# A change to a kernel

A Trainium2 kernel in raw Bass. Each change is traced through the code before it is run; then its result is given, and at the end why.

## The inputs

From the reference program:

~~~python
kernel_name = 'mk_conv_seq_d4_conv_nchw384_r2_b30434'
~~~

The reference program's inputs, by name, type and shape:

~~~text
x: float32 [2, 192, 112, 112]
L0_conv_qkv_w: float32 [192, 576]
L0_conv_proj_w: float32 [192, 192]
L0_conv_proj_b: float32 [192]
L0_conv_ln1_g: float32 [192]
L0_conv_ln1_b: float32 [192]
L0_conv_ln2_g: float32 [192]
L0_conv_ln2_b: float32 [192]
L0_conv_fc1_w: float32 [192, 768]
L0_conv_fc1_b: float32 [768]
L0_conv_fc2_w: float32 [768, 192]
L0_conv_fc2_b: float32 [192]
L1_conv_fusion_w: float32 [192, 384]
L1_conv_fusion_b: float32 [192]
L1_conv_ln_w: float32 [192]
L1_conv_ln_b: float32 [192]
L2_conv_dw_w: float32 [192, 1, 7, 7]
L2_conv_dw_b: float32 [192]
L2_conv_ln_w: float32 [192]
L2_conv_ln_b: float32 [192]
L2_conv_w1: float32 [192, 768]
L2_conv_b1: float32 [768]
L2_conv_grn_gamma: float32 [768]
L2_conv_grn_beta: float32 [768]
L2_conv_w2: float32 [768, 192]
L2_conv_b2: float32 [192]
L3_conv_w_lk: float32 [192, 1, 13, 13]
L3_conv_w_b0: float32 [192, 1, 5, 5]
L3_conv_w_b1: float32 [192, 1, 7, 7]
L3_conv_w_b2: float32 [192, 1, 7, 7]
L3_conv_w_b3: float32 [192, 1, 3, 3]
L3_conv_w_b4: float32 [192, 1, 3, 3]
L3_conv_w_b5: float32 [192, 1, 3, 3]
L3_conv_bn_gamma: float32 [7, 192]
L3_conv_bn_beta: float32 [7, 192]
L3_conv_bn_mean: float32 [7, 192]
L3_conv_bn_var: float32 [7, 192]
~~~

## The kernel

This version passes the check below. Parts that the changes do not touch are left out, as marked.

~~~python
import concourse.bass as bass
from concourse import mybir
from contextlib import ExitStack
F32 = mybir.dt.float32
F32R = mybir.dt.float32r
ALU = mybir.AluOpType
ACT = mybir.ActivationFunctionType
AX = mybir.AxisListType
C = 192
KC = 2
CH = C // KC
HID = 4 * C
MC = HID // 128
IMG, BY, BX = 2, 14, 7
HW = 112
PER = BY * BX
NB = IMG * PER
NP = NB // 2
NS = IMG * BY
NH, HD = 8, 24
ROW = HW * 8
KW = 13
GP = 40
GROWS = 32
GSZ = GROWS * GP
GRUN = 24 * GP
# ... lines 27 to 30 left out
class Step:
    def __init__(self, g, j, unroll):
        self.g, self.j, self.unroll = g, j, unroll
    def ahead(self, k):
        return Step(self.g, self.j + k, self.unroll)
    def blocks(self):
        return [Step(self.g, 2 * self.j + i, 2 * self.unroll) for i in range(2)]
    def back(self, lag):
        return Step(self.g, self.j - lag, self.unroll)
    @property
    def n(self):
        return self.g * self.unroll + self.j
    def upto(self, k):
        return min(self.n + k, NB) if self.fixed else self.n + k
    @property
    def fixed(self):
        return isinstance(self.g, int)
    def reached(self, k):
        return not self.fixed or self.n >= k
    def inside(self, count):
# ... lines 51 to 56 stand in the diff
    assert (count - head) % unroll == 0
    for j in range(head):
        body(Step(0, j, unroll))
    with eng.Fori(0, (count - head) // unroll) as g:
        for j in range(unroll):
            body(Step(g, head + j, unroll))
    for j in range(count, count + lag):
        body(Step(0, j, unroll))
def at_hand(eng, value):
    return value if isinstance(value, int) else eng.snap(eng.to_reg(value))
def view(ap, dims, shift=0):
    return bass.AP(ap.tensor, ap.offset + shift, [list(ap.ap[0])] + [list(d) for d in dims])
def at(ap, i):
    return ap[:, bass.ds(i, 1)].rearrange("p o c -> p (o c)")
def as_f32(ap):
    return ap.bitcast(F32)
def product(nc, out, lhs, rhs, chunks):
    for c in range(chunks):
# ... lines 75 to 77 left out
        last = nc.tensor.matmul(out, ll, rh, start=False, stop=(c == chunks - 1))
    return last
class Scope:
    def __init__(self, nc, tag, stack):
        self.nc, self.tag, self.stack = nc, tag, stack
    def sb(self, name, shape, dtype=F32):
        return self.stack.enter_context(self.nc.sbuf_tensor(f"{self.tag}_{name}", shape, dtype))
    def parts(self, name, shape):
        return self.sb(name + "_hi", shape, F32R), self.sb(name + "_lo", shape, F32R)
    def sem(self, name):
        return self.nc.alloc_semaphore(f"{self.tag}_{name}")
    def sems(self, name, n):
        return [self.sem(f"{name}{i}") for i in range(n)]
def prepare(nc, a, d, stack):
# ... lines 92 to 100 left out
    half = s.sb("half", [CH, KC, 7])
    shift = s.sb("shift", [CH, KC, 7])
    bias = s.sb("bias", [CH, KC])
    zrow = s.sb("zrow", [CH, KC, HW])
    padded = [[s.sb(f"pad{i}{h}", [CH, KC, GSZ]) for h in range(2)] for i in range(2)]
    loaded, var_ok, inv_ok, zeroed, built, biased, stored, chain, cleared = (
        s.sem(x) for x in ("loaded", "var_ok", "inv_ok", "zeroed", "built", "biased", "stored", "chain", "cleared"))
    nload = len(taps) + 1 + 4
    with nc.Block() as block:
        @block.sync
        def _(sp):
# ... lines 112 to 125 left out
            sp.dma_start(d["bias"].rearrange("(k p) -> p k", k=KC), bias[:, :]).then_inc(stored, 16)
            sp.wait_ge(stored, 16 * (2 * IMG + 4 + 1))
        @block.gpsimd
        def _(pool):
            nc.gpsimd.memset(zrow[:, :, :], 0.0).then_inc(zeroed, 1)
            nc.gpsimd.memset(half[:, :, :], -0.5).then_inc(cleared, 1)
            for i in range(2):
                for h in range(2):
                    nc.gpsimd.memset(padded[i][h][:, :, :], 0.0).then_inc(cleared, 1)
            pool.wait_ge(loaded, 16 * nload)
            nc.gpsimd.tensor_scalar(bn[:, 3], bn[:, 3], 1e-5, None, ALU.add).then_inc(var_ok, 1)
            pool.wait_ge(var_ok, 1)
            pool.wait_ge(cleared, 1)
            nc.gpsimd.tensor_tensor(inv[:, :, :], bn[:, 3], half[:, :, :], ALU.pow).then_inc(inv_ok, 1)
        @block.vector
        def _(dve):
            done = [0]
            def then(ins):
                done[0] += 1
                ins.then_inc(chain, 1)
                dve.wait_ge(chain, done[0])
            dve.wait_ge(loaded, 16 * nload)
            dve.wait_ge(inv_ok, 1)
            dve.wait_ge(cleared, 5)
            then(nc.vector.tensor_tensor(inv[:, :, :], inv[:, :, :], bn[:, 0], ALU.mult))
            then(nc.vector.tensor_tensor(shift[:, :, :], inv[:, :, :], bn[:, 2], ALU.mult))
            then(nc.vector.tensor_tensor(shift[:, :, :], bn[:, 1], shift[:, :, :], ALU.subtract))
            nc.vector.reduce_sum(bias[:, :], shift[:, :, :], AX.X).then_inc(biased, 1)
            for k in range(KC):
                then(nc.vector.tensor_scalar(merged[:, k], wt[0][:, k], inv[:, k, 0:1], None, ALU.mult))
                for j in range(1, 7):
                    lo, st = KW // 2 - side[j] // 2 * dilation[j], dilation[j]
                    sub = merged[:, k, lo:KW - lo:st, lo:KW - lo:st]
                    then(nc.vector.scalar_tensor_tensor(sub, wt[j][:, k], inv[:, k, j:j + 1], sub, ALU.mult, ALU.add))
            for i, (src, side_i) in enumerate(((w7, 7), (merged, KW))):
                off = (KW - side_i) // 2
                for h in range(2):
                    for k in range(KC):
                        rows = padded[i][h][:, k, :].rearrange("p (r g) -> p r g", g=GP)[:, GR0 + off:GR0 + off + side_i]
                        then(nc.vector.tensor_copy(rows[:, :, GC0[h] + off:GC0[h] + off + side_i], src[:, k]))
                        if h:
# ... lines 167 to 294 stand in the diff
                    o4 = psPV.rearrange("p (h e c) -> p h e c", h=4, e=2)
                    nc.vector.reciprocal(ri[:, b.buf(2), :].rearrange("p (h e o) -> p h e o", e=2, o=1), o4[:, :, :, HD:HD + 1]).then_inc(q["recip"], 1)
                    dve.wait_ge(q["recip"], b.n + 1)
                    if b.reached(2):
                        dve.wait_ge(q["ot"], b.n - 1)
# ... lines 300 to 426 stand in the diff
                b = t.back(6)
                if b.inside(NB):
                    pe.wait_ge(q["probs"], b.n + 1)
# ... lines 430 to 437 stand in the diff
    def __init__(self, nc, s, X, PS, eps, ring):
        self.nc, self.X, self.eps, self.ring = nc, X, eps, ring
        self.w1 = s.parts("w1", [CH, KC, HID])
        self.b1 = s.sb("b1", [128, MC])
        self.gb = s.sb("gb", [CH, 2, KC])
        self.ident = s.sb("ident", [128, 128])
        self.st = s.sb("st", [128, ring, 6])
        self.mv = s.sb("mv", [128, ring, 2])
        self.ve = s.sb("ve", [128, ring])
        self.rs = s.sb("rs", [128, ring])
        self.small = s.sb("small", [128, 2])
        self.xn = s.sb("xn", [128, 2, C])
        self.h = s.parts("h", [CH, 2, KC * 2, 128])
        self.psU = [PS[:, i, :] for i in range(self.BANKS)]
        self.psT = PS[0:CH, 3, :]
        self.psB = PS[:, 4, 0:MC]
        self.q = {x: s.sem(x) for x in ("ready", "loaded", "w1_ready", "shift", "scaled", "high", "stats", "aggr", "var_ok", "rstd",
                                        "xn_ready", "xt", "h_high", "h_ready", "up", "gelu")}
    def load(self, eng, raw, w, b, g, shift):
        for dst, src in ((raw, w.rearrange("(k p) n -> p k n", k=KC)), (self.b1[:, :], b.rearrange("(m p) -> p m", m=MC)),
                         (self.gb[:, 0, :], g.rearrange("(k p) -> p k", k=KC)), (self.gb[:, 1, :], shift.rearrange("(k p) -> p k", k=KC))):
            eng.dma_start(dst, src).then_inc(self.q["loaded"], 16)
    def constants(self, pool):
        self.nc.gpsimd.memset(self.small[:, 0:1], self.eps).then_inc(self.q["ready"], 1)
        self.nc.gpsimd.memset(self.small[:, 1:2], -0.5).then_inc(self.q["ready"], 1)
        self.nc.gpsimd.memset(self.ident[:, :], 0.0).then_inc(self.q["ready"], 1)
        pool.wait_ge(self.q["ready"], 3)
        self.nc.gpsimd.affine_select(out=self.ident[:, :], in_=self.ident[:, :], compare_op=ALU.not_equal, fill=1.0, base=0,
                                     pattern=[[-1, 128]], channel_multiplier=1).then_inc(self.q["ready"], 1)
        pool.wait_ge(self.q["ready"], 4)
    def shift_bias(self, pe, raw):
        pe.wait_ge(self.q["loaded"], 16 * 4)
# ... lines 470 to 474 left out
        pe.wait_ge(self.q["ready"], 4)
        pe.wait_ge(self.q["w1_ready"], 2)
    def weights(self, dve, raw):
        nc, q = self.nc, self.q
        dve.wait_ge(q["shift"], 1)
        nc.vector.tensor_tensor(self.b1[:, :], self.b1[:, :], self.psB, ALU.add).then_inc(q["w1_ready"], 1)
# ... lines 481 to 487 left out
    def stats(self, dve, b):
        nc, q = self.nc, self.q
        nc.vector.bn_stats(out=self.st[:, b.buf(self.ring), :], in_=at(self.X, b.n)).then_inc(q["stats"], 1)
        reached = at_hand(dve, b.n + 1)
# ... lines 492 to 494 left out
    def rstd(self, pool, b):
# ... lines 496 to 498 left out
        nc.gpsimd.tensor_tensor(self.ve[:, one], self.mv[:, b.buf(self.ring), 1:2], self.small[:, 0:1], ALU.add).then_inc(q["var_ok"], 1)
# ... lines 500 to 502 left out
        nc.gpsimd.tensor_tensor(self.rs[:, one], self.ve[:, one], self.small[:, 1:2], ALU.pow).then_inc(q["rstd"], 1)
# ... lines 504 to 512 left out
    def transpose(self, pe, pair):
        nc, q = self.nc, self.q
        pe.wait_ge(q["xn_ready"], pair.n * 2 + 2)
        if pair.reached(1):
            pe.wait_ge(q["h_ready"], pair.n)
        for k in range(KC):
            for i in range(2):
                at_ = (2 * k + i) * 128
                last = nc.tensor.transpose(self.psT[:, at_:at_ + 128], self.xn[:, i, k * CH:(k + 1) * CH], self.ident[:, :])
        last.then_inc(q["xt"], 1)
# ... lines 523 to 529 left out
    def high(self, act, pair, swapped=False):
# ... lines 531 to 534 left out
        for dst, src in self.pieces(self.h[0], pair, swapped):
            last = nc.scalar.activation(dst, src, ACT.Identity)
        last.then_inc(q["h_high"], 1)
    def low(self, dve, pair, swapped=False):
        nc, q = self.nc, self.q
        dve.wait_ge(q["h_high"], pair.n + 1)
        for (dst, src), (high, _) in zip(self.pieces(self.h[1], pair, swapped), self.pieces(as_f32(self.h[0][:, :, :, :]), pair, swapped)):
# ... lines 542 to 562 left out
def mlp(nc, a, d, X, PS, stack):
# ... lines 564 to 576 left out
    U, HEAD, LAG = 14, 14, 5
    with nc.Block() as block:
# ... lines 579 to 637 left out
        def _(act):
            act.wait_ge(n.q["w1_ready"], 2)
            def body(t):
# ... lines 641 to 644 left out
                if p.inside(NP):
                    act.wait_ge(q["x1t"], p.n + 1)
                    for i, b in enumerate(p.blocks()):
                        if b.reached(2 * BX) and b.buf(BX) == 0:
                            act.wait_ge(stored[b.buf(2 * BX) // BX], b.turn(2 * BX) * 16)
                        for k in range(KC):
                            dst = strip[:, b.buf(2 * BX) // BX, k, :, b.buf(BX) * 16:b.buf(BX) * 16 + 16].rearrange("p r (w c) -> p w r c", w=2)
                            src = psT1[:, (2 * i + k) * 128:(2 * i + k + 1) * 128].rearrange("p (w r c) -> p w r c", w=2, r=8)
# ... lines 653 to 695 left out
def sobel(nc, a, d, X, PS, stack):
# ... lines 697 to 702 left out
    half = s.sb("half", [CH, 8, HW + 1])
# ... lines 704 to 706 left out
    mv = s.sb("mv", [128, BX, 2])
    ve = s.sb("ve", [128, BX])
    rs = s.sb("rs", [128, BX])
    nb = s.sb("nb", [128, BX])
    small = s.sb("small", [128, 2, BX])
    loaded = s.sems("loaded", KC)
    q = {x: s.sem(x) for x in ("wloaded", "ready", "down1", "down2", "ex", "diff", "half", "ey", "fused", "stats", "aggr", "var_ok",
                               "rstd", "shift", "normed", "scaled", "affine", "gelu", "added", "stored")}
    U, HEAD, LAG = 2, 4, 3
    SLAG = 4
    READY = 4
# ... lines 718 to 725 left out
    with nc.Block() as block:
# ... lines 727 to 769 left out
                nc.gpsimd.tensor_tensor(half[:, :, :], diff[:, :, 1:HW + 2], diff[:, :, 0:HW + 1], ALU.add).then_inc(q["half"], 1)
# ... lines 771 to 782 left out
                    nc.gpsimd.tensor_tensor(ve[:, :], mv[:, :, 1], small[:, 0, :], ALU.add).then_inc(q["var_ok"], 1)
# ... lines 784 to 786 left out
                    nc.gpsimd.tensor_tensor(rs[:, :], ve[:, :], small[:, 1, :], ALU.pow).then_inc(q["rstd"], 1)
# ... lines 788 to 792 left out
        def _(dve):
# ... lines 794 to 807 left out
            def body(t):
# ... lines 809 to 824 left out
                done = t.back(3)
# ... lines 826 to 847 left out
            def body(t):
                b = t.back(2)
                if b.inside(NS):
                    act.wait_ge(q["shift"], b.n + 1)
                    act.wait_ge(q["rstd"], b.n + 1)
                    if b.reached(1):
                        act.wait_ge(q["added"], b.n)
                    for j in range(BX):
                        nc.scalar.activation(f[:, j, :], psF(b, j), ACT.Identity, bias=nb[:, j:j + 1], scale=rs[:, j:j + 1]).then_inc(q["normed"], 1)
                    act.wait_ge(q["affine"], b.n + 1)
                    nc.scalar.activation(f[:, :, :], f[:, :, :], ACT.Gelu).then_inc(q["gelu"], 1)
            run_steps(act, NS, U, HEAD, 2, body)
        @block.tensor
        def _(pe):
            pe.wait_ge(q["wloaded"], 64)
            pe.wait_ge(q["ready"], READY)
            def body(t):
                pe.wait_ge(q["ex"], t.n * KC + KC)
                pe.wait_ge(q["ey"], t.n * KC + KC)
                if t.reached(2):
                    pe.wait_ge(q["normed"], t.n * BX - BX)
                for j in range(BX):
                    for e in range(2 * KC):
                        rows = CH + 1 if e == 0 else CH
                        last = nc.tensor.matmul(psF(t, j), edge[0:rows, t.buf(2), e, j, :], wf[0:rows, e, :], start=(e == 0), stop=(e == 2 * KC - 1))
                    last.then_inc(q["fused"], 1)
            run_steps(pe, NS, U, HEAD, 0, body)
def depthwise(nc, tag, turn, q, loaded, taps, bias, X, PS, out, stack):
    s = Scope(nc, tag, stack)
    U, HEAD, LAG, R = 4, 8, 2, 2
    raw = s.sb("raw", [128, U, GRUN])
# ... lines 879 to 889 left out
    with nc.Block() as block:
        @block.sync
        def _(sp):
            sp.dma_start(brow[:, :], bias.partition_broadcast(128)).then_inc(q["bloaded"], 16)
            def body(t):
                b = t.ahead(first)
                if b.reached(U):
                    sp.wait_ge(q["mats_a"], b.n - U + 1)
                    sp.wait_ge(q["mats_b"], b.n - U + 1)
                for h in range(2):
                    src = bass.AP(taps.tensor, taps.offset + h * C * GSZ + t.n * GSZ, [[GP, 8], [1, 8], [1, GRUN]])
                    sp.dma_start(raw[64 * h:64 * h + 64, b.buf(U), :], src).then_inc(loaded[b.buf(U)], 16)
            run_steps(sp, C, U, HEAD, 0, body)
        @block.gpsimd
        def _(pool):
            nc.gpsimd.memset(xs[:, :, :, :], 0.0).then_inc(q["ready"], 1)
            pool.wait_ge(q["ready"], turn + 1)
            def body(t):
# ... lines 908 to 912 left out
                for h in range(2):
                    if h:
                        pool.wait_ge(q["xs_half"], b.n + 1)
                    src = X[64 * h:64 * h + 64, :, bass.ds(t.n, 1)].rearrange("p (y x) o -> p y (x o)", x=BX)
# ... lines 917 to 924 left out
            def body(t):
                b = t.ahead(first)
                if b.reached(R):
                    dve.wait_ge(q["conv"], b.n - R + 1)
                nc.vector.tensor_copy(xc[:, b.buf(R)].rearrange("p i y x -> p (i y x)"), X[:, :, bass.ds(t.n, 1)].rearrange("p b o -> p (b o)"))\
                    .then_inc(q["xc_ready"], 1)
                dve.wait_ge(loaded[b.buf(U)], b.turn(U) * 32 + 32)
                nc.vector.tensor_copy(mats[:, b.buf(R), 0], toeplitz(b, 0)).then_inc(q["mats_a"], 1)
            run_steps(dve, C, U, HEAD, 0, body)
        @block.scalar
        def _(act):
            act.wait_ge(q["bloaded"], 16 * (turn + 1))
            def body(t):
# ... lines 938 to 944 left out
                if c.inside(C):
                    b = c.ahead(first)
                    act.wait_ge(q["conv"], b.n + 1)
                    src = PS[:, b.buf(4), 0:NB]
# ... lines 949 to 963 left out
        def _(pe):
            def body(t):
# ... lines 966 to 972 left out
                src = (xc[:, b.buf(R)], xs[:, b.buf(R)].rearrange("p (i y) x -> p i y x", i=IMG))
# ... lines 974 to 979 left out
def hidden(nc, a, d, X, PS, ss, stack):
    s = Scope(nc, "hid", stack)
    HR = 3
# ... lines 983 to 988 left out
    U, HEAD, LAG = 6, 8, 4
    BY_ACT = 2
    with nc.Block() as block:
# ... lines 992 to 994 left out
            def body(p):
                sp.wait_ge(n.q["gelu"], p.n * n.BANKS + n.BANKS)
                for i, b in enumerate(p.blocks()):
                    sp.dma_start(d["hid"][bass.ds(b.n, 1)].rearrange("o p m t -> (o p) m t"), hid[:, p.buf(HR), :, i * 128:(i + 1) * 128])\
                        .then_inc(stored[p.buf(HR)], 16)
# ... lines 1000 to 1003 left out
        def _(pool):
            n.constants(pool)
            def body(t):
                p = t.back(4)
                if p.inside(NP):
                    for e in range(2):
                        pool.wait_ge(n.q["gelu"], p.n * n.BANKS + n.BANKS)
                        if p.reached(1):
                            pool.wait_ge(q["ss"], p.n * 2 + e - 1)
                        own = MC // 2 - (BY_ACT if e else 0)
                        hb = hid[:, p.buf(HR), e * MC // 2:e * MC // 2 + own, :]
                        nc.gpsimd.tensor_tensor(sq[:, e, 0:own], hb, hb, ALU.mult).then_inc(q["sq"], 1)
                if t.inside(NP):
                    for b in t.blocks():
                        n.rstd(pool, b)
# ... lines 1019 to 1064 left out
            def body(t):
                p = t.back(2)
                if p.inside(NP):
                    n.transpose(pe, p)
                p = t.back(3)
                if p.inside(NP):
                    n.up(pe, p)
            run_steps(pe, NP, U, HEAD, LAG, body)
def response_norm(nc, a, PS, ss, gain2, cvec, stack):
# ... lines 1074 to 1083 left out
    scale = s.sb("scale", [128, IMG, MC])
    psM = PS[:, 0, 0:IMG * MC]
    psC = PS[:, 1, 0:C]
    g = {x: s.sem(x) for x in ("loaded", "ready", "tot", "gx", "sums", "chain", "beta", "const")}
    with nc.Block() as block:
# ... lines 1089 to 1111 left out
        def _(dve):
            done = [0]
            def then(ins):
                done[0] += 1
                ins.then_inc(g["chain"], 1)
                dve.wait_ge(g["chain"], done[0])
# ... lines 1118 to 1131 left out
def project(nc, a, d, X, PS, gain2, cvec, stack):
    s = Scope(nc, "down", stack)
    R = BX
# ... lines 1135 to 1137 left out
    q = {x: s.sem(x) for x in ("resid", "down", "out")}
# ... lines 1139 to 1141 left out
            def body(b):
                if b.reached(R):
                    sp.wait_ge(q["down"], b.n - R + 1)
                sp.dma_start(hid[:, b.buf(R)], d["hid"][bass.ds(b.n, 1)].rearrange("o p m t -> (o p) m t")).then_inc(hloaded[b.buf(R)], 16)
                if b.reached(R):
                    sp.wait_ge(q["out"], b.n - R + 1)
                sp.dma_start(x2[:, b.buf(R), :], d["x2"][bass.ds(b.n, 1)].rearrange("o p c -> (o p) c")).then_inc(xloaded[b.buf(R)], 16)
# ... lines 1149 to 1151 left out
            def body(b):
                pool.wait_ge(xloaded[b.buf(R)], b.turn(R) * 16 + 16)
                nc.gpsimd.tensor_tensor(x2[:, b.buf(R), :], x2[:, b.buf(R), :], cvec[:, :], ALU.add).then_inc(q["resid"], 1)
# ... lines 1155 to 1157 left out
            def body(b):
                dve.wait_ge(q["resid"], b.n + 1)
                dve.wait_ge(q["down"], b.n + 1)
                nc.vector.tensor_tensor(at(X, b.n), PS[:, b.buf(R), 0:C], x2[:, b.buf(R), :], ALU.add).then_inc(q["out"], 1)
# ... lines 1162 to 1165 left out
                def body(b):
                    b = Step(b.g, b.j + img * PER, R)
                    pe.wait_ge(hloaded[b.buf(R)], b.turn(R) * 16 + 16)
                    if b.reached(R):
                        pe.wait_ge(q["out"], b.n - R + 1)
                    for m in range(MC):
                        last = nc.tensor.matmul(PS[:, b.buf(R), 0:C], hid[:, b.buf(R), m, :], gain2[:, img, m, :], start=(m == 0), stop=(m == MC - 1))
                    last.then_inc(q["down"], 1)
                run_steps(pe, PER, R, R, 0, body)
def build(nc, a, out):
# ... lines 1176 to 1178 left out
    d["hid"] = nc.dram_tensor("scratch_hid", [NB, 128, MC, 128], F32, kind="Internal").ap()
    d["taps"] = nc.dram_tensor("scratch_taps", [2, 2, C, GSZ], F32, kind="Internal").ap()
    d["bias"] = nc.dram_tensor("scratch_bias", [C], F32, kind="Internal").ap()
# ... lines 1182 to 1184 left out
    with ExitStack() as whole:
        whole.enter_context(nc.allow_non_contiguous_dma(reason="vectors of 192 to 768 elements, once"))
        X = whole.enter_context(nc.sbuf_tensor("X", [128, NB, C], F32))
        PS = whole.enter_context(nc.psum_tensor("PS", [128, 8, 512], F32))
# ... lines 1189 to 1194 left out
        sems = Scope(nc, "dw", whole)
        convs = ({x: sems.sem(x) for x in ("bloaded", "ready", "mats_a", "mats_b", "xc_ready", "xs_half", "xs_ready", "conv", "result")},
                 sems.sems("loaded", 4))
        with ExitStack() as stack:
            depthwise(nc, "dw7", 0, *convs, d["taps"][0], a["L2_conv_dw_b"], X, PS, None, stack)
        with ExitStack() as both:
            gain2 = both.enter_context(nc.sbuf_tensor("gain2", [128, IMG, MC, C], F32))
            cvec = both.enter_context(nc.sbuf_tensor("cvec", [128, C], F32))
            with nc.sbuf_tensor("ss", [128, NP, MC], F32) as ss:
# ... lines 1204 to 1233 left out
~~~

## The check

Each version is built for the chip and then run in the instruction-level simulator with its race detector on. The run must end, and the outputs must be finite and agree with the reference within bounds. A version can fail by a data race, a semaphore race, a deadlock, NaN or inf, wrong values, a read of memory that it has not written, or a refusal by the build. The simulator fills memory that was never written with NaN and refuses most reads of bytes that still belong to an earlier tile.

## Change 1, to the kernel above

~~~diff
--- before.py
+++ after.py
@@ -51,6 +51,8 @@
         return not self.fixed or 0 <= self.n < count
     def buf(self, ring):
         return self.j % ring
+    def pair(self):
+        return Step(self.g, self.j // 2, self.unroll // 2)
     def turn(self, ring):
         return self.g * (self.unroll // ring) + self.j // ring
 def run_steps(eng, count, unroll, head, lag, body):
@@ -167,128 +169,154 @@
                             n = WRAPC - off
                             then(nc.vector.tensor_copy(rows[:, :, GWRAP + off:GWRAP + off + n], src[:, k, :, 0:n]))
             nc.vector.nop().then_inc(built, 1)
+def split_weights(nc, eng, then, raw_a, raw_b, a_hi, a_lo, b_hi, b_lo):
+    then(nc.vector.tensor_copy(a_hi, raw_a))
+    then(nc.vector.tensor_tensor(a_lo, raw_a, as_f32(a_hi), ALU.subtract))
+    then(nc.vector.tensor_copy(b_hi, raw_b))
+    then(nc.vector.tensor_tensor(b_lo, raw_b, as_f32(b_hi), ALU.subtract))
 def attention(nc, a, d, X, PS, stack):
     s = Scope(nc, "att", stack)
-    XR, XB = 4, 12
-    wqk = s.sb("wqk", [CH, KC, 4, 4, 32])
-    wv = s.sb("wv", [CH, KC, C])
-    wp = s.sb("wp", [CH, KC, C])
-    gb = s.sb("gb", [CH, 2, KC])
-    pb = s.sb("pb", [128, C])
+    XR = 12
+    QK, W = 4 * 128, 4 * 128 + C
+    wa = s.parts("wa", [128, W])
+    wb = s.parts("wb", [128, W])
+    wp = s.sb("wp", [128, KC, C])
+    gb = s.sb("gb", [128, 2, 2])
+    pbrow = s.sb("pbrow", [128, C])
+    qbias = s.sb("qbias", [128, 4])
+    vbias = s.sb("vbias", [CH, KC])
     ident = s.sb("ident", [128, 128])
     x = s.sb("x", [128, XR, C])
     st = s.sb("st", [128, 2, 6])
     mv = s.sb("mv", [128, 4, 2])
     ve = s.sb("ve", [128, 2])
-    rs = s.sb("rs", [128, 4])
-    mhalf = s.sb("mhalf", [128, 1])
+    rs = s.sb("rs", [128, 2])
+    mhalf = s.sb("mhalf", [128, 2])
     xn = s.sb("xn", [128, 2, C])
-    xpb = s.sb("xpb", [128, XB, C])
-    h = s.sb("h", [CH, 2, KC, 128])
-    qk = s.sb("qk", [128, 2, 4, 128])
-    vbd = s.sb("vbd", [128, 6, 2, 4, 2, HD + 1])
+    ha = s.parts("ha", [128, 2, 256])
+    hb = s.sb("hb", [128, 2, 256], F32R)
+    qk = s.sb("qk", [128, 2, 4, 256])
+    vbd = s.sb("vbd", [128, 4, 2, 4, 2, HD + 1])
     mx = s.sb("mx", [128, 2, NH])
-    sd = s.sb("sd", [128, 2, 512])
-    p = s.sb("p", [128, 4, 512])
+    p = s.sb("p", [128, 3, 512])
     pt = s.sb("pt", [128, 2, 4, 128])
     ri = s.sb("ri", [128, 2, NH])
     o = s.sb("o", [128, 2, C])
-    ot = s.sb("ot", [CH, 2, KC, 128])
+    ot = s.sb("ot", [128, 2, KC, 128])
+    raw = p[:, :, :].rearrange("p a b -> p (a b)")[:, 0:2 * W].rearrange("p (s w) -> p s w", s=2)
     psS = PS[:, 0:4, 0:128]
     psPV = PS[:, 0, 128:328]
     psPJ = PS[:, 1, 128:128 + C]
-    psT = PS[0:CH, 7, 0:256]
-    psOT = PS[0:CH, 7, 256:512]
-    psQK = PS[:, 5, :]
-    psV = PS[:, 6, 0:C]
+    psOT = PS[0:CH, 2, 128:384]
     psPT = PS[:, 4, :]
-    wloaded, ready, loaded = s.sem("wloaded"), s.sem("ready"), s.sems("loaded", XR)
-    names = ("stats", "aggr", "var_ok", "rstd", "xn_ready", "xt", "h_ready", "qk", "qk_ready", "v", "v_ready",
+    psQK = [PS[:, 5, 256 * i:256 * i + 256] for i in range(2)]
+    psV = [PS[:, 6, 256 * i:256 * i + C] for i in range(2)]
+    psT = PS[:, 7, :]
+    psB = PS[:, 7, 0:4]
+    psVB = PS[0:CH, 7, 8:8 + KC]
+    psPB = PS[96:97, 6, 0:C]
+    wloaded, ready, loaded = s.sem("wloaded"), s.sem("ready"), s.sems("loaded", 4)
+    names = ("cleared", "bias", "bias_kept", "pbias", "weights", "chain",
+             "stats", "aggr", "var_ok", "rstd", "xn_ready", "xt", "h_high", "h_ready", "qk", "qk_ready", "v", "v_ready",
              "scores", "max", "shifted", "probs", "pt", "pt_ready", "pv", "recip", "o_ready", "ot", "ot_ready",
-             "proj", "resid", "xpb_ready")
+             "proj", "resid")
     q = {x: s.sem(x) for x in names}
-    READY = 5 + 6 * 2
+    LOADS = 3 + 3 + 6 + 1 + 1
+    READY = 4 + 4 * 2
     HEAD, LAG, U = 16, 9, 12
     with nc.Block() as block:
         @block.sync
         def _(sp):
-            nc.sync.dma_start(wv[:, :, :], a["L0_conv_qkv_w"].rearrange("(k p) n -> p k n", k=KC)[:, :, 2 * C:3 * C]).then_inc(wloaded, 16)
-            nc.sync.dma_start(wp[:, :, :], a["L0_conv_proj_w"].rearrange("(k p) n -> p k n", k=KC)).then_inc(wloaded, 16)
-            nc.sync.dma_start(gb[:, 0, :], a["L0_conv_ln1_g"].rearrange("(k p) -> p k", k=KC)).then_inc(wloaded, 16)
-            nc.sync.dma_start(gb[:, 1, :], a["L0_conv_ln1_b"].rearrange("(k p) -> p k", k=KC)).then_inc(wloaded, 16)
-            nc.sync.dma_start(pb[:, :], a["L0_conv_proj_b"].partition_broadcast(128)).then_inc(wloaded, 16)
-            sp.wait_ge(ready, 1)
-            for k in range(KC):
-                for ch in range(4):
-                    src = a["L0_conv_qkv_w"][k * CH:(k + 1) * CH, ch * CH:(ch + 1) * CH].rearrange("p (h e) -> p h e", e=HD)
-                    nc.sync.dma_start(wqk[:, k, ch, :, 0:HD], src).then_inc(wloaded, 16)
+            w = a["L0_conv_qkv_w"]
+            sp.wait_ge(q["cleared"], 1)
+            for at_, (lo, hi), slot in (((0, 128), (0, 128), 0), ((0, 64), (128, 192), 1), ((64, 128), (128, 192), 1)):
+                sp.dma_start(raw[at_[0]:at_[1], slot, 0:QK].rearrange("p (h e) -> p h e", e=32)[:, :, 0:HD],
+                             w[lo:hi, 0:2 * C].rearrange("p (h e) -> p h e", e=HD)).then_inc(wloaded, 16)
+                sp.dma_start(raw[at_[0]:at_[1], slot, QK:W], w[lo:hi, 2 * C:3 * C]).then_inc(wloaded, 16)
+                for i, name in enumerate(("ln1_g", "ln1_b")):
+                    sp.dma_start(gb[at_[0]:at_[1], i, slot:slot + 1], a["L0_conv_" + name][lo:hi].rearrange("(p o) -> p o", o=1)).then_inc(wloaded, 16)
+            sp.dma_start(wp[0:CH, :, :], a["L0_conv_proj_w"].rearrange("(k p) n -> p k n", k=KC)).then_inc(wloaded, 16)
+            sp.dma_start(pbrow[96:97, :], a["L0_conv_proj_b"].partition_broadcast(1)).then_inc(wloaded, 16)
             def body(t):
                 if t.reached(XR):
-                    sp.wait_ge(q["xn_ready"], t.n - XR + 1)
-                    sp.wait_ge(q["xpb_ready"], t.n - XR + 1)
-                sp.dma_start(x[:, t.buf(XR), :], d["x"][bass.ds(t.n, 1)].rearrange("o p c -> (o p) c")).then_inc(loaded[t.buf(XR)], 16)
+                    sp.wait_ge(q["resid"], t.n - XR + 1)
+                if t.reached(4):
+                    sp.wait_ge(q["stats"], t.n - 3)
+                sp.dma_start(x[:, t.buf(XR), :], d["x"][bass.ds(t.n, 1)].rearrange("o p c -> (o p) c")).then_inc(loaded[t.buf(4)], 16)
             run_steps(sp, NB, U, HEAD, 0, body)
         @block.gpsimd
         def _(pool):
-            nc.gpsimd.memset(wqk[:, :, :, :, :], 0.0).then_inc(ready, 1)
+            nc.gpsimd.memset(p[:, :, :], 0.0).then_inc(q["cleared"], 1)
             nc.gpsimd.memset(mhalf[:, :], -0.5).then_inc(ready, 1)
-            nc.gpsimd.memset(ident[:, :], 0.0).then_inc(ready, 1)
             nc.gpsimd.memset(vbd[:, :, :, :, :, :], 0.0).then_inc(ready, 1)
-            pool.wait_ge(ready, 4)
+            pool.wait_ge(q["cleared"], 1)
+            pool.wait_ge(ready, 2)
+            nc.gpsimd.memset(ot[96:97, :, 0, :], 1.0).then_inc(ready, 1)
+            pool.wait_ge(ready, 3)
+            nc.gpsimd.memset(ident[:, :], 0.0).then_inc(q["cleared"], 1)
+            pool.wait_ge(q["cleared"], 2)
             nc.gpsimd.affine_select(out=ident[:, :], in_=ident[:, :], compare_op=ALU.not_equal, fill=1.0, base=0,
                                     pattern=[[-1, 128]], channel_multiplier=1).then_inc(ready, 1)
-            pool.wait_ge(wloaded, 16 * 13)
-            def body(t):
-                if t.inside(NB):
-                    reached = at_hand(pool, t.n + 1)
-                    pool.wait_ge(ready, READY)
-                    pool.wait_ge(q["aggr"], reached)
-                    nc.gpsimd.tensor_scalar(ve[:, t.buf(2):t.buf(2) + 1], mv[:, t.buf(4), 1:2], 1e-5, None, ALU.add).then_inc(q["var_ok"], 1)
-                    pool.wait_ge(q["var_ok"], t.n + 1)
-                    if t.reached(4):
-                        pool.wait_ge(q["xn_ready"], t.n - 3)
-                    nc.gpsimd.tensor_tensor(rs[:, t.buf(4):t.buf(4) + 1], ve[:, t.buf(2):t.buf(2) + 1], mhalf[:, :], ALU.pow).then_inc(q["rstd"], 1)
-                    if t.reached(XB):
-                        pool.wait_ge(q["resid"], t.n - XB + 1)
-                    nc.gpsimd.tensor_tensor(xpb[:, t.buf(XB), :], x[:, t.buf(XR), :], pb[:, :], ALU.add).then_inc(q["xpb_ready"], 1)
+            def body(t):
+                if t.j % 2 == 0 or not t.inside(NB):
+                    return
+                u = t.pair()
+                both = slice(t.buf(4) - 1, t.buf(4) + 1)
+                reached = at_hand(pool, t.n + 1)
+                pool.wait_ge(ready, READY)
+                pool.wait_ge(q["aggr"], reached)
+                nc.gpsimd.tensor_scalar(ve[:, :], mv[:, both, 1], 1e-5, None, ALU.add).then_inc(q["var_ok"], 1)
+                pool.wait_ge(q["var_ok"], u.n + 1)
+                if t.reached(2):
+                    pool.wait_ge(q["xn_ready"], t.n - 1)
+                nc.gpsimd.tensor_tensor(rs[:, :], ve[:, :], mhalf[:, :], ALU.pow).then_inc(q["rstd"], 1)
+                pool.wait_ge(q["rstd"], u.n + 1)
+                if u.reached(1):
+                    pool.wait_ge(q["xt"], u.n)
+                for i in range(2):
+                    nc.gpsimd.tensor_scalar(xn[:, i, :], x[:, t.buf(XR) - 1 + i, :], mv[:, t.buf(4) - 1 + i, 0:1], rs[:, i:i + 1],
+                                            ALU.subtract, ALU.mult).then_inc(q["xn_ready"], 1)
             run_steps(pool, NB, U, HEAD, 0, body)
         @block.vector
         def _(dve):
-            dve.wait_ge(ready, 5)
-            for b in range(6):
+            done = [0]
+            def then(ins):
+                done[0] += 1
+                ins.then_inc(q["chain"], 1)
+                dve.wait_ge(q["chain"], done[0])
+            dve.wait_ge(ready, 4)
+            for b in range(4):
                 for e in range(2):
                     nc.vector.memset(vbd[64 * e:64 * e + 64, b, :, :, e, HD:HD + 1], 1.0).then_inc(ready, 1)
-            def body(t):
-                b = t.back(4)
+            dve.wait_ge(q["bias"], 1)
+            then(nc.vector.tensor_copy(qbias[:, :], psB))
+            nc.vector.tensor_copy(vbias[:, :], psVB).then_inc(q["bias_kept"], 1)
+            for i in range(2):
+                then(nc.vector.tensor_scalar(raw[:, i, :], raw[:, i, :], gb[:, 0, i:i + 1], None, ALU.mult))
+            split_weights(nc, dve, then, raw[:, 0, :], raw[:, 1, :], wa[0][:, :], wa[1][:, :], wb[0][:, :], wb[1][:, :])
+            dve.wait_ge(q["pbias"], 1)
+            nc.vector.tensor_tensor(wp[96:97, 0, :], psPB, pbrow[96:97, :], ALU.add).then_inc(q["weights"], 1)
+            def body(t):
+                b = t.back(9)
                 if b.inside(NB):
-                    dve.wait_ge(q["scores"], b.n + 1)
-                    s4 = psS.rearrange("p h (e m) -> p h e m", e=2)
-                    nc.vector.reduce_max(mx[:, b.buf(2), :].rearrange("p (h e) -> p h e", e=2), s4, AX.X).then_inc(q["max"], 1)
-                    dve.wait_ge(q["max"], b.n + 1)
-                    if b.reached(2):
-                        dve.wait_ge(q["probs"], b.n - 1)
-                    nc.vector.tensor_tensor(sd[:, b.buf(2), :].rearrange("p (h e m) -> p h e m", h=4, e=2), s4,
-                                            view(mx[:, b.buf(2), :], [[2, 4], [1, 2], [0, 64]]), ALU.subtract).then_inc(q["shifted"], 1)
-                b = t.back(1)
-                if b.inside(NB):
-                    dve.wait_ge(q["rstd"], b.n + 1)
-                    if b.reached(2):
-                        dve.wait_ge(q["xt"], b.n - 1)
-                    nc.vector.tensor_scalar(xn[:, b.buf(2), :], x[:, b.buf(XR), :], mv[:, b.buf(4), 0:1], rs[:, b.buf(4):b.buf(4) + 1],
-                                            ALU.subtract, ALU.mult).then_inc(q["xn_ready"], 1)
+                    dve.wait_ge(q["proj"], b.n + 1)
+                    nc.vector.tensor_tensor(at(X, b.n), psPJ, x[:, b.buf(XR), :], ALU.add).then_inc(q["resid"], 1)
                 b = t
                 if b.inside(NB):
-                    dve.wait_ge(loaded[b.buf(XR)], 16 * (b.turn(XR) + 1))
+                    dve.wait_ge(loaded[b.buf(4)], 16 * (b.turn(4) + 1))
                     nc.vector.bn_stats(out=st[:, b.buf(2), :], in_=x[:, b.buf(XR), :]).then_inc(q["stats"], 1)
                     reached = at_hand(dve, b.n + 1)
                     dve.wait_ge(ready, READY)
+                    if b.reached(4):
+                        dve.wait_ge(q["xn_ready"], b.n - 3)
                     dve.wait_ge(q["stats"], reached)
                     nc.vector.bn_aggr(out=mv[:, b.buf(4), :], in_=st[:, b.buf(2), :]).then_inc(q["aggr"], 1)
-                b = t.back(9)
-                if b.inside(NB):
-                    dve.wait_ge(q["proj"], b.n + 1)
-                    dve.wait_ge(q["xpb_ready"], b.n + 1)
-                    nc.vector.tensor_tensor(at(X, b.n), psPJ, xpb[:, b.buf(XB), :], ALU.add).then_inc(q["resid"], 1)
+                b = t.back(2)
+                if b.inside(NB) and b.j % 2 == 0:
+                    u = b.pair()
+                    dve.wait_ge(q["h_high"], u.n + 1)
+                    nc.vector.tensor_tensor(ha[1][:, u.buf(2), :], psT[:, 0:256], as_f32(ha[0][:, u.buf(2), :]), ALU.subtract)
+                    nc.vector.tensor_tensor(hb[64:128, u.buf(2), :], psT[0:64, 256:512], as_f32(hb[0:64, u.buf(2), :]), ALU.subtract).then_inc(q["h_ready"], 1)
                 b = t.back(7)
                 if b.inside(NB):
                     dve.wait_ge(q["pv"], b.n + 1)
@@ -300,127 +328,128 @@
                     nc.vector.tensor_tensor(o[:, b.buf(2), :].rearrange("p (e h c) -> p h e c", h=4, e=2), o4[:, :, :, 0:HD],
                                             view(ri[:, b.buf(2), :], [[2, 4], [1, 2], [0, HD]]), ALU.mult).then_inc(q["o_ready"], 1)
                 b = t.back(6)
-                if b.inside(NB):
+                if b.inside(NB) and b.j % 2 == 1:
                     dve.wait_ge(q["pt"], b.n + 1)
                     if b.reached(2):
                         dve.wait_ge(q["pv"], b.n - 1)
                     nc.vector.tensor_copy(pt[:, b.buf(2), :, :].rearrange("p h n -> p (h n)"), psPT).then_inc(q["pt_ready"], 1)
+                b = t.back(5)
+                if b.inside(NB):
+                    dve.wait_ge(q["scores"], b.n + 1)
+                    s4 = psS.rearrange("p h (e m) -> p h e m", e=2)
+                    nc.vector.reduce_max(mx[:, b.buf(2), :].rearrange("p (h e) -> p h e", e=2), s4, AX.X).then_inc(q["max"], 1)
+                    dve.wait_ge(q["max"], b.n + 1)
+                    if b.reached(3):
+                        dve.wait_ge(q["pt"], b.n - 2)
+                    nc.vector.tensor_tensor(p[:, b.buf(3), :].rearrange("p (h e m) -> p h e m", h=4, e=2), s4,
+                                            view(mx[:, b.buf(2), :], [[2, 4], [1, 2], [0, 64]]), ALU.subtract).then_inc(q["shifted"], 1)
             run_steps(dve, NB, U, HEAD, LAG, body)
         @block.scalar
         def _(act):
-            act.wait_ge(wloaded, 16 * 13)
+            act.wait_ge(q["weights"], 1)
             act.wait_ge(ready, READY)
             def body(t):
-                b = t.back(2)
-                if b.inside(NB):
-                    act.wait_ge(q["xt"], b.n + 1)
-                    if b.reached(2):
-                        act.wait_ge(q["v"], b.n - 1)
-                    for k in range(KC):
-                        last = nc.scalar.activation(h[:, b.buf(2), k, :], psT[:, k * 128:(k + 1) * 128],
-                                                    ACT.Identity, bias=gb[:, 1, k:k + 1], scale=gb[:, 0, k:k + 1])
-                    last.then_inc(q["h_ready"], 1)
-                b = t.back(4)
+                b = t.back(6)
                 if b.inside(NB):
                     act.wait_ge(q["shifted"], b.n + 1)
-                    if b.reached(4):
-                        act.wait_ge(q["pt"], b.n - 3)
-                    nc.scalar.activation(p[:, b.buf(4), :], sd[:, b.buf(2), :], ACT.Exp, scale=float(HD) ** -0.5).then_inc(q["probs"], 1)
-                b = t.back(3)
-                if b.inside(NB):
-                    act.wait_ge(q["qk"], b.n + 1)
-                    if b.reached(2):
-                        act.wait_ge(q["scores"], b.n - 1)
-                    nc.scalar.activation(qk[:, b.buf(2), :, :], psQK.rearrange("p (c n) -> p c n", c=4), ACT.Identity).then_inc(q["qk_ready"], 1)
-                    act.wait_ge(q["v"], b.n + 1)
-                    if b.reached(6):
-                        act.wait_ge(q["pv"], b.n - 5)
-                    for w in range(2):
-                        for e in range(2):
-                            src = psV[64 * w:64 * w + 64, :].rearrange("p (e h c) -> p e h c", e=2, h=4)[:, e]
-                            last = nc.scalar.activation(vbd[64 * e:64 * e + 64, b.buf(6), w, :, e, 0:HD], src, ACT.Identity)
-                    last.then_inc(q["v_ready"], 1)
+                    nc.scalar.activation(p[:, b.buf(3), :], p[:, b.buf(3), :], ACT.Exp, scale=float(HD) ** -0.5).then_inc(q["probs"], 1)
+                b = t.back(2)
+                if b.inside(NB) and b.j % 2 == 0:
+                    u = b.pair()
+                    act.wait_ge(q["xt"], u.n + 1)
+                    if u.reached(2):
+                        act.wait_ge(q["qk"], u.n * 4 - 4)
+                        act.wait_ge(q["v"], u.n * 2 - 2)
+                    nc.scalar.activation(ha[0][:, u.buf(2), :], psT[:, 0:256], ACT.Identity)
+                    nc.scalar.activation(hb[0:64, u.buf(2), :], psT[0:64, 256:512], ACT.Identity).then_inc(q["h_high"], 1)
                 b = t.back(8)
                 if b.inside(NB):
                     act.wait_ge(q["ot"], b.n + 1)
                     if b.reached(2):
                         act.wait_ge(q["proj"], b.n - 1)
-                    nc.scalar.activation(ot[:, b.buf(2), :, :], psOT.rearrange("p (k n) -> p k n", k=KC), ACT.Identity).then_inc(q["ot_ready"], 1)
+                    nc.scalar.activation(ot[0:CH, b.buf(2), :, :], psOT.rearrange("p (k n) -> p k n", k=KC), ACT.Identity).then_inc(q["ot_ready"], 1)
+                b = t.back(6)
+                if b.inside(NB) and b.j % 2 == 0:
+                    act.wait_ge(q["pt"], b.n + 1)
+                    if b.reached(2):
+                        act.wait_ge(q["pv"], b.n - 1)
+                    nc.scalar.activation(pt[:, b.buf(2), :, :].rearrange("p h n -> p (h n)"), psPT, ACT.Identity).then_inc(q["pt_ready"], 1)
+                b = t.back(3)
+                if b.inside(NB):
+                    act.wait_ge(q["v"], b.n + 1)
+                    if b.reached(4):
+                        act.wait_ge(q["pv"], b.n - 3)
+                    for w in range(2):
+                        for e in range(2):
+                            src = psV[b.buf(2)][64 * w:64 * w + 64, :].rearrange("p (e h c) -> p e h c", e=2, h=4)[:, e]
+                            last = nc.scalar.activation(vbd[64 * e:64 * e + 64, b.buf(4), w, :, e, 0:HD], src, ACT.Identity)
+                    last.then_inc(q["v_ready"], 1)
+                    u, half = b.pair(), b.j % 2
+                    for i in range(2):
+                        ch = 2 * half + i
+                        act.wait_ge(q["qk"], u.n * 4 + ch + 1)
+                        if u.reached(2) and ch == 0:
+                            act.wait_ge(q["scores"], u.n * 2 - 2)
+                        nc.scalar.activation(qk[:, u.buf(2), ch, :], psQK[i], ACT.Identity, bias=qbias[:, ch:ch + 1]).then_inc(q["qk_ready"], 1)
             run_steps(act, NB, U, HEAD, LAG, body)
         @block.tensor
         def _(pe):
-            pe.wait_ge(wloaded, 16 * 13)
+            pe.wait_ge(wloaded, 16 * LOADS)
+            for ch in range(4):
+                m = slice(ch * 128, ch * 128 + 128)
+                nc.tensor.matmul(psB[:, ch:ch + 1], raw[:, 0, m], gb[:, 1, 0:1], start=True, stop=False)
+                nc.tensor.matmul(psB[:, ch:ch + 1], raw[0:64, 1, m], gb[0:64, 1, 1:2], start=False, stop=True)
+            for k in range(KC):
+                m = slice(QK + k * CH, QK + k * CH + CH)
+                nc.tensor.matmul(psVB[:, k:k + 1], raw[:, 0, m], gb[:, 1, 0:1], start=True, stop=False)
+                last = nc.tensor.matmul(psVB[:, k:k + 1], raw[0:64, 1, m], gb[0:64, 1, 1:2], start=False, stop=True)
+            last.then_inc(q["bias"], 1)
+            pe.wait_ge(q["bias_kept"], 1)
+            for k in range(KC):
+                last = nc.tensor.matmul(psPB, vbias[:, k:k + 1], wp[0:CH, k, :], start=(k == 0), stop=(k == KC - 1))
+            last.then_inc(q["pbias"], 1)
+            pe.wait_ge(q["weights"], 1)
             pe.wait_ge(ready, READY)
-            def body(t):
-                b = t.back(4)
-                if b.inside(NB):
-                    pe.wait_ge(q["qk_ready"], b.n + 1)
-                    if b.reached(1):
-                        pe.wait_ge(q["shifted"], b.n)
-                    if b.reached(6):
-                        pe.wait_ge(q["resid"], b.n - 5)
-                    if b.reached(4):
-                        pe.wait_ge(q["o_ready"], b.n - 3)
-                    for e in range(2):
-                        for w in range(2):
-                            for hh in range(4):
-                                rows = qk[32 * hh:32 * hh + HD, b.buf(2), :, 64 * w:64 * w + 64]
-                                last = nc.tensor.matmul(psS[64 * w:64 * w + 64, hh, 64 * e:64 * e + 64], rows[:, e, :], rows[:, 2 + e, :], start=True, stop=True)
-                    last.then_inc(q["scores"], 1)
+            def terms(u, cols):
+                i = u.buf(2)
+                return ((ha[0][:, i, cols], wa[0]), (ha[0][:, i, cols], wa[1]), (ha[1][:, i, cols], wa[0]), (hb[:, i, cols], wb[0]), (hb[:, i, cols], wb[1]))
+            def body(t):
                 b = t.back(2)
-                if b.inside(NB):
-                    pe.wait_ge(q["xn_ready"], b.n + 1)
-                    if b.reached(1):
-                        pe.wait_ge(q["h_ready"], b.n)
-                    if b.reached(7):
-                        pe.wait_ge(q["ot_ready"], b.n - 6)
-                    for k in range(KC):
-                        last = nc.tensor.transpose(psT[:, k * 128:(k + 1) * 128], xn[:, b.buf(2), k * CH:(k + 1) * CH], ident[:, :])
+                if b.inside(NB) and b.j % 2 == 0:
+                    u = b.pair()
+                    pe.wait_ge(q["xn_ready"], u.n * 2 + 2)
+                    if u.reached(1):
+                        pe.wait_ge(q["h_ready"], u.n)
+                    for i in range(2):
+                        nc.tensor.transpose(psT[:, i * 128:(i + 1) * 128], xn[:, i, 0:128], ident[:, :])
+                        last = nc.tensor.transpose(psT[0:64, 256 + i * 128:256 + (i + 1) * 128], xn[:, i, 128:C], ident[:, :])
                     last.then_inc(q["xt"], 1)
-                b = t.back(3)
-                if b.inside(NB):
-                    pe.wait_ge(q["h_ready"], b.n + 1)
-                    if b.reached(1):
-                        pe.wait_ge(q["qk_ready"], b.n)
-                    for ch in range(4):
-                        for k in range(KC):
-                            last = nc.tensor.matmul(psQK[:, ch * 128:(ch + 1) * 128], wqk[:, k, ch, :, :].rearrange("p h e -> p (h e)"),
-                                                    h[:, b.buf(2), k, :], start=(k == 0), stop=(k == KC - 1))
-                    last.then_inc(q["qk"], 1)
                 b = t.back(9)
                 if b.inside(NB):
                     pe.wait_ge(q["ot_ready"], b.n + 1)
                     if b.reached(1):
                         pe.wait_ge(q["resid"], b.n)
-                    pe.wait_ge(q["shifted"], b.upto(6))
-                    for k in range(KC):
-                        last = nc.tensor.matmul(psPJ, ot[:, b.buf(2), k, :], wp[:, k, :], start=(k == 0), stop=(k == KC - 1))
-                    last.then_inc(q["proj"], 1)
+                    pe.wait_ge(q["shifted"], b.upto(4))
+                    nc.tensor.matmul(psPJ, ot[0:CH + 1, b.buf(2), 0, :], wp[0:CH + 1, 0, :], start=True, stop=False)
+                    nc.tensor.matmul(psPJ, ot[0:CH, b.buf(2), 1, :], wp[0:CH, 1, :], start=False, stop=True).then_inc(q["proj"], 1)
                 b = t.back(7)
                 if b.inside(NB):
                     pe.wait_ge(q["pt_ready"], b.n + 1)
                     pe.wait_ge(q["v_ready"], b.n + 1)
                     if b.reached(1):
                         pe.wait_ge(q["o_ready"], b.n)
-                    pe.wait_ge(q["shifted"], b.upto(4))
+                    pe.wait_ge(q["shifted"], b.upto(2))
                     for w in range(2):
                         for hp in range(4):
                             last = nc.tensor.matmul(psPV[64 * w:64 * w + 64, hp * 50:hp * 50 + 50], pt[:, b.buf(2), hp, 64 * w:64 * w + 64],
-                                                    vbd[:, b.buf(6), w, hp, :, :].rearrange("p e c -> p (e c)"), start=True, stop=True)
+                                                    vbd[:, b.buf(4), w, hp, :, :].rearrange("p e c -> p (e c)"), start=True, stop=True)
                     last.then_inc(q["pv"], 1)
-                b = t.back(3)
-                if b.inside(NB):
-                    if b.reached(1):
-                        pe.wait_ge(q["v_ready"], b.n)
-                    for k in range(KC):
-                        last = nc.tensor.matmul(psV, h[:, b.buf(2), k, :], wv[:, k, :], start=(k == 0), stop=(k == KC - 1))
-                    last.then_inc(q["v"], 1)
                 b = t.back(8)
                 if b.inside(NB):
                     pe.wait_ge(q["o_ready"], b.n + 1)
                     if b.reached(1):
                         pe.wait_ge(q["ot_ready"], b.n)
-                    pe.wait_ge(q["h_ready"], b.upto(7))
+                    pe.wait_ge(q["shifted"], b.upto(3))
                     for k in range(KC):
                         last = nc.tensor.transpose(psOT[:, k * 128:(k + 1) * 128], o[:, b.buf(2), k * CH:(k + 1) * CH], ident[:, :])
                     last.then_inc(q["ot"], 1)
@@ -430,8 +459,46 @@
                     if b.reached(1):
                         pe.wait_ge(q["pt_ready"], b.n)
                     for hp in range(4):
-                        last = nc.tensor.transpose(psPT[:, hp * 128:hp * 128 + 128], p[:, b.buf(4), hp * 128:hp * 128 + 128], ident[:, :])
+                        last = nc.tensor.transpose(psPT[:, hp * 128:hp * 128 + 128], p[:, b.buf(3), hp * 128:hp * 128 + 128], ident[:, :])
                     last.then_inc(q["pt"], 1)
+                b = t.back(5)
+                if b.inside(NB):
+                    u, half = b.pair(), b.j % 2
+                    pe.wait_ge(q["qk_ready"], u.n * 4 + 4)
+                    if b.reached(1):
+                        pe.wait_ge(q["shifted"], b.n)
+                    if b.reached(4):
+                        pe.wait_ge(q["resid"], b.n - 3)
+                    if b.reached(3):
+                        pe.wait_ge(q["ot_ready"], b.n - 2)
+                    if b.reached(2):
+                        pe.wait_ge(q["o_ready"], b.n - 1)
+                    for e in range(2):
+                        for w in range(2):
+                            for hh in range(4):
+                                rows = qk[32 * hh:32 * hh + HD, u.buf(2), :, 128 * half + 64 * w:128 * half + 64 * w + 64]
+                                last = nc.tensor.matmul(psS[64 * w:64 * w + 64, hh, 64 * e:64 * e + 64], rows[:, e, :], rows[:, 2 + e, :], start=True, stop=True)
+                    last.then_inc(q["scores"], 1)
+                b = t.back(3)
+                if b.inside(NB):
+                    u, half = b.pair(), b.j % 2
+                    pe.wait_ge(q["h_ready"], u.n + 1)
+                    if b.reached(2):
+                        pe.wait_ge(q["v_ready"], b.n - 1)
+                    parts = terms(u, slice(128 * half, 128 * half + 128))
+                    for i, (hc, wc) in enumerate(parts):
+                        last = nc.tensor.matmul(psV[b.buf(2)], hc, wc[:, QK:W], start=(i == 0), stop=(i == 4))
+                    last.then_inc(q["v"], 1)
+                    parts = terms(u, slice(0, 256))
+                    for i in range(2):
+                        ch = 2 * half + i
+                        if half:
+                            pe.wait_ge(q["qk_ready"], u.n * 4 + ch - 1)
+                        elif u.reached(1):
+                            pe.wait_ge(q["qk_ready"], u.n * 4 + ch - 1)
+                        for j, (hc, wc) in enumerate(parts):
+                            last = nc.tensor.matmul(psQK[i], wc[:, ch * 128:ch * 128 + 128], hc, start=(j == 0), stop=(j == 4))
+                        last.then_inc(q["qk"], 1)
             run_steps(pe, NB, U, HEAD, LAG, body)
 class NormUp:
     BANKS = MC // 2
~~~

### Trace

1. Hunks in order.
   - `Step.pair()` is new and gives `Step(g, j // 2, unroll // 2)`.
   - `split_weights` is new. `attention` gets new buffers: `wa`, `wb`, `ha` and `hb` in F32R, `raw` aliased onto `p`, and `qbias`, `vbias`, `pbrow`.
   - PSUM: `psOT` moves to bank 2, `psQK` becomes two halves of bank 5, `psV` two halves of bank 6, and `psT` all of bank 7. Setup uses `psB`, `psVB` (bank 7) and `psPB` (bank 6).
   - sync: 14 weight loads; x ring of 12 over four `loaded` semaphores.
   - gpsimd: statistics and `xn` by pairs.
   - vector: setup chain, low halves of h, odd `pt` copies, subtraction into `p`.
   - scalar: high halves, even `pt` copies, four `qk` copies per pair.
   - tensor: setup biases, five-term products, new lags.

2. Does `pair()` count properly? NB is 196, HEAD 16, U 12, and 180 % 12 = 0. In the loop j starts at 16, so n = 12g+16 and the pair is 6g+8, half of it. Rings 2, 3, 4 and 12 divide 12, and ring 2 divides 6. Odd t has `buf(XR)` at least 1, so `t.buf(XR) - 1` never goes negative.

3. Is `raw` clean? It needs 2·704 = 1408 of the 1536 elements in `p`. The sync engine waits `cleared` ≥ 1, which only the memset of `p` can meet, because the `ident` memset follows `pool.wait_ge(q["cleared"], 1)`. Loads number 6 + 6 + 1 + 1 = 14 = `LOADS`, and PE waits for all. The pad columns stay zero from the memset. Vector scales `raw` only after `bias`, incremented on the last PE read. Every later `raw` read goes through `then`, before any `p` subtraction on the same engine.

4. Setup PSUM: each start=True group in bank 7 finishes before the next begins, and clearing bits leaves data. PE waits `bias_kept` before `psPB`. `wp[96:97, 0, :]` is written before `weights`; `ot` row 96 is memset to 1.0 before `ready` reaches 3, and scalar writes only `ot[0:CH]`. The 97-row product is defined. `ready` totals 4 + 8 = `READY`.

5. Algebra: beta times the unscaled weight gives the q, k and v biases, and the v bias passes through softmax into the projection row. `hb` stacks hi over lo against `wb` with its 64 rows duplicated, so the five terms omit only lo·lo of the first 128 rows. The values hold.

6. Space: X takes 150528 B per partition. Attention: wa and wb 11264, wp 1536, gb/pbrow/qbias/vbias 808, ident 512, x 9216, statistics 104, xn 1536, ha and hb 6144, qk 8192, vbd 6400, mx and ri 128, p 6144, pt 4096, o 1536, ot 2048. That is 59664, total 210192 against about 208 KiB. About 2.7 KiB is left if nothing else is live; lines 1189 to 1194 are left out.

7. x ring and pool. Slot reuse waits `resid` ≥ t−11; the shared `loaded` semaphore waits `stats` ≥ t−3, so load t−4 is consumed. `rs` waits `xn_ready` ≥ t−1 = 2u, and `xn` waits `xt` ≥ u. `mv` waits `xn_ready` ≥ b−3. All match their rings.

8. Can `pt_ready` be met by different increments? Scalar increments for even blocks and vector for odd. PE's transpose of block b waits `pt_ready` ≥ b, and the copy of b waits `pt` ≥ b+1, so the two engines alternate strictly.

9. Deadlock, middle step t=40 (blocks: xT 38, PJ 31, PV 33, OT 32, pT 34, S 35, V/QK 37). S(35) wants `resid` 32, `ot_ready` 33, `o_ready` 34. Block 31's resid, block 32's ot copy and block 33's o come from step 40 of vector and scalar, fed by PE work already issued in that step. pT(34) wants `probs` 35, the first thing scalar does in step 40. No cycle appears. In the first trips the `inside` and `reached` tests drop the missing blocks; in the tail `upto` clamps at 196.

10. Buffer reuse: `ha`/`hb` wait `qk` ≥ 4u−4 and `v` ≥ 2u−2; `qk` waits `scores` ≥ 2u−2; `vbd` waits `pv` ≥ b−3; `p` waits `pt` ≥ b−2. All are exact.

11. Banks 0 to 3: before S, PE waits the readers of PV, PJ and OT. Before PV, PJ and OT it waits `shifted` through `upto(2)`, `upto(4)` and `upto(3)`, each t−5 in count, the latest S. Bank 7: vector reads after `h_high`, and PE rewrites after `h_ready`. These close by bank, not merely by bytes.

12. Bank 6: can V(b) be written to one half while scalar reads the other? At t=5, S(0) waits `qk_ready` ≥ 4, which follows scalar's V copy of block 1. From t=6, `probs` ≥ t−5 follows scalar's whole step t−1. At t=4, V(1) waits only `h_ready` ≥ 1, so it is unordered with scalar's read of `psV[0]` for block 0: disjoint bytes, same bank, same partitions.

13. Bank 5: `psQK = [PS[:, 5, 256 * i:256 * i + 256] for i in range(2)]`. For u=0, half=0, PE writes `psQK[0]`, increments `qk` to 1, and goes straight on to `psQK[1]` with no wait. Scalar waits `qk` ≥ 1 and reads `psQK[0]`. For half=1, channel 3 waits `qk_ready` ≥ 2 (4u+ch−1), which does not include channel 2's copy, the third. At u=10, channel 1 waits 40, while scalar's channel 0 copy is the 41st.

14. Does another line order them? Between the two groups PE meets only that `qk_ready` wait, so no transitive order exists. The Trainium skill (PSUM) states that a TensorE write and a ScalarE read on one bank and quadrant at once collide even at disjoint columns. The old code had bank 5 as one region, and kept `psT` and `psOT` apart in bank 7 by `h_ready` and `ot_ready`, though their columns differ. The new halves are guarded by bytes only.

15. Weighing: the arithmetic, counts and byte-level reuse hold. The open place is bank 5, in every step, with bank 6 once at the start. The bank 6 pair at t=4 or the first bank 5 pair at t=3 comes first; both are PE writes against a scalar read of the same bank. The forecast is a PSUM bank conflict. The doubt is whether the detector judges by bank or only by bytes; by bytes this version would pass.

Verdict before the run: it fails with a data race (chance of passing: 36 in 100).

### Result

The version failed with a data race.

~~~text
PsumBankConflict: PSUM bank conflict (core 0): Activation READ(PS) and the earlier PE WRITE(PS) both use PSUM bank 5, partitions 0-31, and nothing orders them: the earlier instruction is PE instruction #33 and engine Activation is only synchronized with PE instructions through #28.
Prior Instruction I-2085 :  PE Matmult out=[dt.float32@PS_set+2816:[[4096, 128], [1, 256]]] in=[dt.float32r@att_hb_set:[[512, 128], [1, 256]], dt.float32r@att_wb_lo_set+128:[[704, 128], [1, 128]]] start_tensor_calc=False stop_tensor_calc=True tile_size=(128, 128) tile_position=(0, 0)  update:S[att_qk]++1
Current Instruction I-1358 : ACT Activation wait:S[att_qk]>=1 out=[dt.float32@att_qk_set:[[2048, 128], [1, 256]]] in=[dt.float32@PS_set+2560:[[4096, 128], [1, 256]], dt.float32@att_qbias_set:[[4, 128], [1, 1]], 1, 0] func=ActivationFunctionType.Identity  update:S[att_qk_ready]++1
~~~

## Trying a fix

Step 13 found it: PE #33 ends `psQK[1]` while Activation, synchronized through #28 by `att_qk` >= 1, reads `psQK[0]`; both are bank 5. Scalar and PE can trade the bank whole, both halves at a time. Step 12's bank 6 slip needs `v_ready` of the previous block.

~~~diff
--- before.py
+++ after.py
@@ -388,5 +388,5 @@
                     for i in range(2):
                         ch = 2 * half + i
-                        act.wait_ge(q["qk"], u.n * 4 + ch + 1)
+                        act.wait_ge(q["qk"], u.n * 4 + 2 * half + 2)
                         if u.reached(2) and ch == 0:
                             act.wait_ge(q["scores"], u.n * 2 - 2)
@@ -484,6 +484,6 @@
                     u, half = b.pair(), b.j % 2
                     pe.wait_ge(q["h_ready"], u.n + 1)
-                    if b.reached(2):
-                        pe.wait_ge(q["v_ready"], b.n - 1)
+                    if b.reached(1):
+                        pe.wait_ge(q["v_ready"], b.n)
                     parts = terms(u, slice(128 * half, 128 * half + 128))
                     for i, (hc, wc) in enumerate(parts):
@@ -494,7 +494,7 @@
                         ch = 2 * half + i
                         if half:
-                            pe.wait_ge(q["qk_ready"], u.n * 4 + ch - 1)
+                            pe.wait_ge(q["qk_ready"], u.n * 4 + 2)
                         elif u.reached(1):
-                            pe.wait_ge(q["qk_ready"], u.n * 4 + ch - 1)
+                            pe.wait_ge(q["qk_ready"], u.n * 4)
                         for j, (hc, wc) in enumerate(parts):
                             last = nc.tensor.matmul(psQK[i], wc[:, ch * 128:ch * 128 + 128], hc, start=(j == 0), stop=(j == 4))
~~~

Scalar now reads bank 5 only after both channels of a half are written, and PE rewrites it only after all earlier copies; bank 6 passes block by block. The new waits want only scalar's previous step, which from step 6 `probs` already covers, so no cycle should appear. The remaining risk is another conflict or a numerical fault that the early stop hid. Chance of passing: 73 in 100.

The patched version passed the check.

The pass confirms that ordering banks 5 and 6 whole meets the check; the patched version was not run on a chip. The patch cures the fault. It gives up filling `psQK[1]` while `psQK[0]` is drained, and, at step 4, writing one half of `psV` while the other is read; the bank rule allows neither. The `v_ready` line was not tested alone: by the code it adds order only at step 4. Of the new waits, only PE's want scalar's previous step; scalar's `qk` wait wants both groups that PE writes in the same step.

## Why change 1 failed

The rule, which the Trainium skill's PSUM page states, is that a TensorE write and a ScalarE read of one bank and quadrant must be ordered even at disjoint columns. Before the change `qk` and `qk_ready` passed bank 5 over whole, once per block, and PE's `v_ready` ≥ `b.n` did so for bank 6.

On a chip, overlapping accesses raise `PSUM_COLLISION` and colliding reads mostly return wrong data; not run.

The trace in hindsight. Steps 13 and 14 decided it and hold: the counter after channel 0, then the missing order before channel 1, with the collision rule for disjoint columns. Step 15 left open whether the detector judges by bank or by bytes; the conflict it reported lies between disjoint halves, so it judges by bank. Of the two places step 15 named without choosing between them, the t=3 one came first. Step 12's bank 6 conflict at t=4 was not reached; the patched version closes it by waiting for `v_ready` ≥ `b.n` from block 1 on. Step 6 left open whether left-out lines hold more space; the run got past the build.

To carry over. When two engines use one PSUM bank on the same 32-partition quadrant, check that each access by one is ordered, before or after, against every access by the other, even at disjoint columns. Where PE fills column halves that another engine drains, a wait that covers only one's own half is not enough.
